# A change to a kernel

A Trainium2 kernel in raw Bass. Each change is traced through the code before it is run; then its result is given, and at the end why.

## The inputs

From the reference program:

~~~python
kernel_name = 'mk_hybrid_d2_jaxref_r8_bd36d2'
~~~

The reference program's inputs, by name, type and shape:

~~~text
L0_attn_a_hidden_states: float32 [16, 256, 128]
L0_attn_a_Wq: float32 [1024, 128]
L0_attn_a_bq: float32 [1024]
L0_attn_a_Wk: float32 [1024, 128]
L0_attn_a_bk: float32 [1024]
L0_attn_a_Wv: float32 [1024, 128]
L0_attn_a_bv: float32 [1024]
L0_attn_a_Wo: float32 [128, 1024]
L0_attn_a_bo: float32 [128]
L0_attn_b_w_qkv: float32 [128, 384]
L0_attn_b_w_out: float32 [128, 128]
L0_ffn_w_gate: int32 [384, 128]
L0_ffn_w_up: int32 [384, 128]
L0_ffn_w_down: int32 [128, 384]
L1_attn_a_w_attn: float32 [384, 128]
L1_attn_a_w_proj: float32 [128, 128]
L1_attn_b_Wq: float32 [128, 128]
L1_attn_b_bq: float32 [128]
L1_attn_b_Wk: float32 [128, 128]
L1_attn_b_bk: float32 [128]
L1_attn_b_Wv: float32 [128, 128]
L1_attn_b_bv: float32 [128]
L1_attn_b_Wo: float32 [128, 128]
L1_attn_b_bo: float32 [128]
L1_attn_b_U: float32 [8, 8]
L1_attn_b_V: float32 [8, 8]
L1_ffn_w_gate: float32 [352, 128]
L1_ffn_w_up: float32 [352, 128]
L1_ffn_w_down: float32 [128, 352]
~~~

## The kernel

This version passes the check below. Parts that the changes do not touch are left out, as marked.

~~~python
from contextlib import ExitStack
import concourse.bass as bass
import numpy as np
from concourse import mybir
F32 = mybir.dt.float32
F32R = mybir.dt.float32r
BF16 = mybir.dt.bfloat16
I32 = mybir.dt.int32
ACT = mybir.ActivationFunctionType
ALU = mybir.AluOpType
AX = mybir.AxisListType
P = 128
SEQS, TOK, DIM = 16, 256, 128
TILES = TOK // P
BATCH = SEQS
RING = 2
FIRST = 2
HEADS = 16
BIG_D = 64
BIG = HEADS * BIG_D
CHUNKS = BIG // P
# ... lines 22 to 32 left out
EPS = 1e-5
# ... lines 34 to 36 left out
GROUPS = 4
AHEAD = {"band": None, "causal": "ffn0", "chunk": "ffn0", "lowrank": "ffn1", "end": "ffn1"}
# ... lines 39 to 41 left out
UNITS = [(kind, b) for kind in (*ATTENTIONS, "end") for b in range(BATCH)]
SCORE_FILLS = {"band": 6, "causal": 6, "chunk": 2, "lowrank": 8}
EXP_FILLS = {"band": 2, "causal": 2, "chunk": 1, "lowrank": 2}
EXP_GROUPS = {"band": 4, "causal": 4, "chunk": 2, "lowrank": 4}
# ... lines 46 to 49 left out
def norm_steps(ahead):
    quantised = [("xq", i) for i in range(len(XQ_OPS))] if ahead == "ffn1" else []
    return [("xn", bool(ahead)), *quantised, ("xT", bool(ahead)), ("low", bool(ahead))]
def forward_steps(kind):
# ... lines 54 to 66 stand in the diff
            if j >= CAST_LAG:
                steps.append(("cast", j - CAST_LAG))
        return steps + [("v", 0), ("v", 1)]
    return steps + [("qk", 0), ("rope",), ("cast", 0), ("cast", 1), ("stack",), ("v", 0)]
def maxima_steps(kind):
    return [("score", i) for i in range(SCORE_FILLS[kind])] + [("parts",)] * (kind != "end")
def back_steps(kind):
    steps = [("nm",)]
    for g in range(EXP_GROUPS[kind] + 1):
        if g < EXP_GROUPS[kind]:
            steps += [("S", g, f) for f in range(EXP_FILLS[kind])]
        if g:
            steps.append(("V", g - 1))
# ... lines 80 to 94 stand in the diff
        "xT": [("pe", 0.22)],
        "low": [("act", 0.28), ("dve", 0.34)],
        "ffn": [("pe", 0.65), ("act", 0.91)] if i == 3 else [("pe", 0.97), ("act", 0.36)] if fp4
        else [("pe", 0.95), ("act", 0.49)] if i == 1 else [("pe", 0.48), ("act", 0.28)],
# ... lines 99 to 105 stand in the diff
        "qk": [("pe", 0.72), ("act", 0.85)] if big else [("pe", 0.72 if low else 1.43)],
        "rope": [("dve", 0.8)] if low else [("dve", 1.3), ("pool", 1.25)],
        "cast": [("act", 0.52)] if big else [("act", 0.52), ("pool", 1.1)],
# ... lines 109 to 112 left out
        "stack": [("sp", 7.6)],
        "v": [("pe", 1.4), ("act", 0.92)] if big else [("pe", 0.67), ("act", 0.28)],
        "score": [("pe", {"band": 0.78, "causal": 0.56 if i > 1 else 0.77, "chunk": 0.3, "lowrank": 0.24}.get(kind)), ("dve", 1.13)],
        "parts": [("pool", 1.0)],
        "nm": [("pe", 0.12), ("act", 0.28)],
        "S": [("pe", {"band": 0.99 if narrow else 1.74, "causal": 0.55 if narrow else 0.8, "chunk": 0.52, "lowrank": 0.48}.get(kind)),
              ("act", 0.49 if narrow else 0.92)],
        "V": [("pe", {"band": 2.24, "causal": 0.79, "chunk": 0.61, "lowrank": 1.13}.get(kind))]
        + ([("act", 0.77 if i == GROUPS - 1 else 0.49)] if big else [("act", 0.92)] * (step == LAST_V.get(kind))),
        "den": [("pe", 0.22), ("dve", 1.22)],
        "rden": [("pe", 0.12), ("act", 0.28)],
# ... lines 124 to 130 stand in the diff
    same = u and AHEAD[UNITS[u - 1][0]] == AHEAD[kind]
    if eng == "pe":
        if name == "fp4t":
            yield u, ("fp4q", step[1]), "dve"
        if name == "xT":
            yield u, ("xq", 1) if step[1] and AHEAD[kind] == "ffn1" else ("xn", step[1]), "pool"
# ... lines 137 to 140 left out
        if name == "down":
# ... lines 142 to 170 left out
    if eng == "dve":
# ... lines 172 to 189 left out
        if name == "sum" and step[1] >= 2:
            yield u, ("sum", step[1] - 2), "pool"
        elif name == "sum" and u:
            yield u - 1, ("sum", CHUNKS - 2 + step[1]), "pool"
        if name == "rope":
            yield u, ("qk", 0), "pe"
            if u > BATCH:
                yield u - 1, ("cast", 1), "pool"
        if step == ("score", 0) and u >= 2:
            yield u - 2, ("parts",), "pool"
# ... lines 200 to 205 stand in the diff
            yield u - 1, ("cos", CHUNKS - 2 + step[1]), "pool"
        if name == "low":
            yield u, ("xT", step[1]), "pe"
        if name == "cast" and kind == "band":
            yield u, ("sum", step[1]), "pool"
            if step[1] == 0 and u:
                yield u - 1, ("score", SCORE_FILLS["band"] - 1), "pe"
        elif step == ("cast", 0):
            yield u, ("rope",), "dve" if kind == "lowrank" else "pool"
            if u > BATCH:
                yield u - 1, ("stack",), "sp"
        elif step == ("cast", 1):
            yield u, ("cast", 0), "pool"
        if name == "v" and u == BATCH:
            yield u, ("clear",), "pool"
        elif name == "v" and u >= RING:
            yield u - RING, LAST_V[UNITS[u - RING][0]], "pe"
        if name == "S" and step[1] >= 2:
            yield u, ("V", step[1] - 2), "pe"
        elif name == "S" and u:
# ... lines 226 to 232 stand in the diff
                yield (u - 1, ("xq", 0), "dve") if step[1] and same and AHEAD[kind] == "ffn1" else (u - 1, ("xT", step[1]), "pe")
        if name == "parts":
# ... lines 235 to 253 left out
    if eng == "sp" and name == "stack":
        yield u, ("cast", 1), "pool"
        if u == BATCH:
            yield u, ("zero",), "pool"
        if u >= BATCH + RING:
# ... lines 259 to 261 left out
BACK_FILLS = ("nm", "S", "den", "rden", "scale", "ctx", "ctxT", "out")
FRONT_FILLS = ("xT", "ffn", "down", "qk", "v", "score", "fp4t")
ENGINES = ("pe", "act", "dve", "pool", "sp")
STAGES = ("tail", "finish", "forward", "operands", "maxima", "back")
SETTLE = {"pe": 0.18, "act": 0.12, "dve": 0.1, "pool": 0.08, "sp": 4.0}
WAKE = {"pe": 0.05, "act": 0.03, "dve": 0.03, "pool": 0.07, "sp": 0.1}
# ... lines 268 to 303 stand in the diff
        return kind != "band"
    if name == "qk":
        return kind in ("band", "lowrank")
    if name == "ffn":
        return step[1] == 2 and AHEAD[kind] == "ffn0"
    return name in ("xT", "down", "nm", "den", "rden", "ctx", "ctxT", "out")
def released_by(u, step):
    name, small = step[0], UNITS[u][0] != "band"
    if name in ("xT", "down"):
        return u, ({"xT": "low", "down": "res"}[name], *step[1:]), "dve"
# ... lines 314 to 320 left out
def queued():
    stages = {stage: [] for stage in STAGES}
    for u, (kind, _) in enumerate(UNITS):
        if kind != "band":
            stages["forward"] += [(u, step) for step in forward_steps(kind)]
            stages["finish"] += [(u, step) for step in finish_steps(kind)]
# ... lines 327 to 335 left out
    for stage, steps in stages.items():
        for u, step in steps:
            before_this = None
            for eng, time in work(UNITS[u][0], step):
                waits = [*needs(u, step, eng)] + [before_this] * (before_this is not None)
                queues[stage, eng].append((u, step, time, waits))
                before_this = (u, step, eng)
    earlier = {(u, step, eng): waits + [(*q[i - 1][:2], eng)] * (i > 0)
               for (_, eng), q in queues.items() for i, (u, step, _, waits) in enumerate(q)}
# ... lines 345 to 358 left out
def make_plan():
# ... lines 360 to 365 left out
    while left:
# ... lines 367 to 370 left out
        for eng in ENGINES:
            best = None
            for stage in STAGES:
                key = stage, eng
                if heads[key] == len(queues[key]):
                    continue
                u, step, time, waits = queues[key][heads[key]]
                if key not in ready:
                    if any(w not in done for w in waits):
                        continue
                    ready[key] = max((done[w] for w in waits), default=0.0) + WAKE[eng]
# ... lines 382 to 392 left out
        _, start, key = pick
        (stage, eng), (u, step, time, _) = key, queues[key][heads[key]]
# ... lines 395 to 410 left out
        free[eng] = start + time
        done[u, step, eng] = start + time + SETTLE[eng]
        order[eng].append(("back" if stage in ("back", "tail") else "front", u, step))
    return order, slots, max(free.values())
ORDER, SLOT, MODEL_END = make_plan()
def numbered(eng, half, wanted):
    keys = [(u, step) for h, u, step in ORDER[eng] if h == half and wanted(u, step)]
    return {key: i for i, key in enumerate(keys)}
def stats_numbered(eng):
# ... lines 420 to 432 stand in the diff
    ctx = ExitStack()
    with ctx:
        def sb(name, shape, dt=F32):
            return ctx.enter_context(nc.sbuf_tensor(name, shape, dt))
        def ps(name, shape):
            return ctx.enter_context(nc.psum_tensor(name, shape, F32))
        loop_sems = []
        def sem(name, kept=False):
            s = ctx.enter_context(nc.semaphore(name))
            if not kept:
                loop_sems.append(s)
            return s
# ... lines 445 to 452 left out
        eps = sb("eps", [P, TILES])
        rope = {"band": sb("rope_band", [P, 2, TOK]), "causal": sb("rope_causal", [P, 2, TOK]),
                "chunk": sb("rope_chunk", [P, 2, TOK])}
# ... lines 456 to 458 left out
        band_o = sb("band_o", [P, CHUNKS, DIM])
        small_qkv = {n: [sb(f"{n}_qkv{i}", [P, 5, P], F32R) for i in range(2)] for n in SMALL}
        small_o = {n: sb(f"{n}_o", [P, DIM]) for n in SMALL}
        low_bias = sb("low_bias", [P, 3])
        const_row = [sb(f"const_row{i}", [1, DIM]) for i in range(2)]
        const = {n: sb(f"const_{n}", [P, DIM]) for n in CONSTANT}
        int_gu = sb("int_gu", [P, H0C, 2, P], F32R)
        int_d = sb("int_d", [P, H0C, DIM])
# ... lines 467 to 474 stand in the diff
        xn_attn = sb("xn", [P, TILES, DIM])
# ... lines 476 to 496 left out
        rden = sb("rden", [P, TILES, HEADS])
        den_sb = sb("den_sb", [P, TOK])
        small_d = sb("small_d", [P, 2, TOK])
        ctxT = sb("ctxT", [P, CHUNKS, TOK])
# ... lines 501 to 529 left out
        scratch = nc.dram_tensor("scratch", [2, TERMS, P, TOK], BF16, kind="Internal").ap()
        x0_loaded = sem("x0_loaded", kept=True)
# ... lines 532 to 538 stand in the diff
        front_full = sem("front_full")
        back_full = sem("back_full")
# ... lines 541 to 571 left out
        dve_link = sem("dve_link")
# ... lines 573 to 578 left out
        def quantise(v, link, buffers, dst, src, n, keep, which, pieces=1):
# ... lines 580 to 633 left out
        def loaded(eng, *names):
            for n in names:
                eng.wait_ge(loads[a["loads"].index(n)], 16)
        def load_tokens(sp, b, landed):
            sp.dma_start(x[:, b], a["x"][b].rearrange("(t p) c -> p t c", p=P)).then_inc(landed, 16)
        with nc.Block() as block:
            @block.sync
            def _(sp):
                for n in a["loads"]:
                    if n in targets:
                        sp.dma_start(targets[n], a[n]).then_inc(loads[a["loads"].index(n)], 16)
# ... lines 645 to 651 left out
            def _(pool):
# ... lines 653 to 666 left out
            def _(act):
                loaded(act, "band_qk_a")
                nc.scalar.activation(qk_half(0, 0), st_qk[0], ACT.Copy).then_inc(set_high, 1)
                loaded(act, "band_v")
                nc.scalar.activation(band_v[0][:], st_v, ACT.Copy).then_inc(set_high, 1)
                loaded(act, "band_qk_b")
                nc.scalar.activation(qk_half(0, 1), st_qk[1], ACT.Copy).then_inc(set_high, 1)
                loaded(act, "small")
                for i, n in enumerate(("causal", "chunk")):
                    nc.scalar.activation(small_qkv[n][0][:], st_small[:, i], ACT.Copy).then_inc(set_high, 1)
# ... lines 677 to 679 left out
            def _(dve):
                linked = [0]
                def link(ins):
                    linked[0] += 1
                    ins.then_inc(dve_link, 1)
                    dve.wait_ge(dve_link, linked[0])
# ... lines 686 to 703 left out
                link(nc.vector.tensor_copy(small_o["lowrank"][:], slots[:, 0, 512:512 + P]))
# ... lines 705 to 707 left out
                for i in range(2):
                    nc.vector.tensor_tensor(const_row[i][:], slots[0:1, 1, 512 * i:512 * i + P], st_bo[:, i], ALU.add).then_inc(set_dve, 1)
# ... lines 710 to 713 left out
            def _(pe):
# ... lines 715 to 752 left out
        def released(eng, u, step):
            eng.wait_ge(slot_free[SLOT[u, step][1]], SLOT[u, step][2] + 1)
# ... lines 755 to 765 left out
        with nc.Block() as block:
            @block.sync
            def _(sp):
                def front_half(u, step):
                    kind, b = UNITS[u]
                    if kind == "end" and step == ("res",):
                        sp.wait_ge(x_final, b + 1)
                        sp.dma_start(out[b].rearrange("(t p) c -> p t c", p=P), x[:, b]).then_inc(stored, 16)
# ... lines 774 to 776 left out
                    sp.wait_ge(split_done, s + 1)
                    if s:
                        sp.wait_ge(stack_loaded, 64 * s)
# ... lines 780 to 782 left out
                    for t, n in ((0, 3), (3, 2), (5, 1)):
                        sp.dma_start(scratch[1, t:t + n].rearrange("t p n -> p t n"),
                                     parts[:, 0:n, 1, :]).then_inc(scratch_written, 16)
                    sp.wait_ge(scratch_written, WRITES * (s + 1))
                    sp.wait_ge(back_full, last_exp(max(u - RING, BATCH - RING) if s < RING else u - RING) + 1)
                    sp.wait_ge(stack_zeroed, 1)
                    for qk in range(2):
                        rows = scratch[qk].rearrange("t (d h) n -> (t d) h n", h=HEADS)
                        for half in range(2):
                            sp.dma_start(stack[qk][64 * half:64 * half + KROWS, b % RING],
                                         rows[:, half::2, :]).then_inc(stack_loaded, 16)
                walk("sp", front_half, None)
# ... lines 795 to 804 stand in the diff
                    linked[0] += 1
                    ins.then_inc(pool_link, 1)
                    pool.wait_ge(pool_link, linked[0])
                def norm(u, ahead):
                    b = UNITS[u][1]
                    xn = xn_ffn if ahead else xn_attn
                    if ahead and u == BATCH:
                        pool.wait_ge(pv_done, gbase[BATCH - RING + 1])
                    elif ahead and qbase[u]:
                        pool.wait_ge(xq_scaled, qbase[u])
                    elif u > BATCH * ahead:
# ... lines 816 to 823 stand in the diff
                    last = SCORE_FILLS[UNITS[u][0]] - 1
                    for i in range(max(0, last - SLOTS + 1), last + 1):
# ... lines 826 to 830 left out
                    link(nc.gpsimd.tensor_copy(p1, twice(src)))
                    link(nc.gpsimd.tensor_tensor(rest, src, p1[:, :, 0, :], ALU.subtract))
                    link(nc.gpsimd.tensor_copy(p2, twice(rest)))
                    nc.gpsimd.tensor_tensor(p3, twice(rest), p2, ALU.subtract).then_inc(nm_ready, 1)
                def clear_values():
                    pool.wait_ge(pv_done, gbase[BATCH])
                    link(nc.gpsimd.memset(small_va, 0.0))
                    nc.gpsimd.memset(small_va[:, :, :, :, SD:SD + 1].rearrange("p b t h d -> p (b t h) d"), 1.0).then_inc(values_clear, 1)
# ... lines 839 to 844 stand in the diff
                    if step == ("parts",):
                        negated_maxima(u)
                    if step == ("rope",) and kind != "lowrank":
                        pool.wait_ge(rope_ready, 2 * (sbase[u] + 1))
                        nc.gpsimd.tensor_tensor(small_r, small_r, small_d[:], ALU.add).then_inc(rot_ready, 1)
                    if step == ("bias",):
                        pool.wait_ge(xn_ready, 2 * (XN_NO[u, False] + 1))
                        nc.gpsimd.tensor_tensor(x[:, b], x[:, b], const[kind][:].unsqueeze(1).to_broadcast([P, TILES, DIM]),
                                                ALU.add).then_inc(const_added, 1)
                    if step == ("clear",):
                        clear_values()
                    if step == ("zero",):
                        pool.wait_ge(back_full, last_exp(BATCH - RING) + 1)
# ... lines 858 to 870 left out
                    if step[0] == "cos":
# ... lines 872 to 876 left out
                        nc.gpsimd.tensor_tensor(rope_part[:, c % 2, 0], biased[:, c % 2], rope["band"][:, 0:1, :].to_broadcast([P, 2, TOK]),
                                                ALU.mult).then_inc(cosine_ready, 1)
                    if step[0] == "sum":
# ... lines 880 to 886 left out
                        nc.gpsimd.tensor_tensor(band_r[:, b % RING, j], part[:, 0], part[:, 1], ALU.add).then_inc(band_sum, 1)
                    if kind in SMALL and step == ("cast", 0):
# ... lines 889 to 891 left out
                        nc.gpsimd.tensor_tensor(small_d[:], small_r, parts[:, 0], ALU.subtract).then_inc(rest1, 1)
                    if kind in SMALL and step == ("cast", 1):
                        s = sbase[u]
                        pool.wait_ge(cast2, s + 1)
# ... lines 896 to 907 stand in the diff
                    copy((xT_ffn if ahead else xT_attn)[0][:], slot(u, ("xT", ahead))[:, 0:TOK]).then_inc(xh_ready, 1)
                def ffn(u, i):
                    kind = AHEAD[UNITS[u][0]]
                    n, F = FRONT_NO[u, ("ffn", i)], slot(u, ("ffn", i))
                    if i < 3:
                        act.wait_ge(front_full, n + 1)
                        if kind == "ffn0":
# ... lines 915 to 917 left out
                            nc.scalar.activation(dst, gate, ACT.Tanh, scale=0.5 / 127.0).then_inc(th_ready, 1)
                        else:
                            nc.scalar.activation(th[i - 1][:, 0:HID1], F[:, 0:HID1], ACT.Tanh, scale=0.5).then_inc(th_ready, 1)
# ... lines 921 to 927 left out
                             F[0:H1C[2], :, 2 * P:3 * P]).then_inc(free_sem(u, ("ffn", i)), 1)
# ... lines 929 to 934 stand in the diff
                        high_part(u, step[1])
                    if kind == "band" and name == "qk":
# ... lines 937 to 941 left out
                        for qk in range(2):
                            nc.scalar.activation(biased[:, c % 2, qk], slot(u, step)[:, TOK * qk:TOK * (qk + 1)], ACT.Identity,
                                                 bias=bias_qk[:, j, qk:qk + 1]).then_inc(biased_ready, 1)
# ... lines 945 to 966 left out
                    if kind in SMALL and name == "v":
                        n = FRONT_NO[u, step]
                        act.wait_ge(front_full, n + 1)
                        if u == BATCH:
# ... lines 971 to 974 left out
                             slot(u, step)[:, 0:TOK].rearrange("p (t h d) -> p t h d", t=TILES, d=SD)).then_inc(free_sem(u, step), 1)
# ... lines 976 to 981 stand in the diff
                        copy((nmT if name == "nm" else rdT)[:], slot(u, step).bitcast(BF16)[:, 0:TOK]).then_inc(free_sem(u, step), 1)
                    if name == "S":
# ... lines 984 to 988 left out
                        nc.scalar.activation(probs[:, g % 2, step[2], :, 0:width],
                                             slot(u, step).rearrange("p (a n) -> p a n", a=2)[:, :, 0:width],
                                             ACT.Exp, scale=(BIG_D if kind == "band" else SD) ** -0.5).then_inc(free_sem(u, step), 1)
                    if name == "V":
# ... lines 993 to 996 left out
                        if kind == "band":
                            copy(ctxT[:, 2 * g:2 * g + 2, :], ctx_ps[:, 0, :].rearrange("p (c n) -> p c n", c=2)).then_inc(ctx_free, 1)
# ... lines 999 to 1003 left out
                        else:
                            copy(ctxT[:, 0:4, :].rearrange("p (a g) n -> p a (g n)", a=2), ctx_ps[:]).then_inc(ctx_free, 1)
                    if name == "ctxT":
                        n = BACK_NO[u, step]
                        act.wait_ge(back_full, n + 1)
                        copy(ctxT[:, 4, :], slot(u, step)[:, 0:TOK]).then_inc(free_sem(u, step), 1)
                walk("act", front_half, back_half)
            @block.vector
            def _(dve):
                linked = [0]
                def link(ins):
# ... lines 1015 to 1027 stand in the diff
                        dve.wait_ge(xq_ready, qbase[u])
                    quantise(nc.vector, link, tokens_q, None, xn_ffn.rearrange("p t c -> p (t c)"), TILES * DIM, 1.0, XQ_OPS[0])
                    dve.sem_inc(xq_scaled, 1)
                def low_part(u, ahead):
                    hi, lo = xT_ffn if ahead else xT_attn
                    dve.wait_ge(xh_ready, LOW_NO[u, ahead] + 1)
                    nc.vector.tensor_tensor(lo[:], slot(u, ("xT", ahead))[:, 0:TOK], hi[:], ALU.subtract).then_inc(free_sem(u, ("xT", ahead)), 1)
                def ffn(u, i):
# ... lines 1036 to 1040 left out
                    elif u == BATCH:
                        dve.wait_ge(band_sum, BATCH * CHUNKS)
                    else:
                        released(dve, u - 1, ("ffn", 2))
                        if AHEAD[UNITS[u - 1][0]] == "ffn0":
                            dve.wait_ge(front_full, FRONT_NO[u - 1, ("down",)] + 1)
# ... lines 1047 to 1056 left out
                    nc.vector.tensor_tensor(h_out, g_out, up, ALU.mult).then_inc(free_sem(u, ("ffn", i)), 1)
                def quantise_hidden(u, i):
# ... lines 1059 to 1063 left out
                    quantise(nc.vector, link, hidden_q, None, h1.rearrange("p t c -> p (t c)"), TILES * HID1, 0.5, QUANT_OPS[i])
                    if i == 1:
                        dve.sem_inc(hq_scaled, 1)
                def down(u):
                    n, b = FRONT_NO[u, ("down",)], UNITS[u][1]
                    dve.wait_ge(front_full, n + 1)
                    xb = x[:, b].rearrange("p t c -> p (t c)")
                    scale = 0.5 / 127.0 ** 3 if AHEAD[UNITS[u][0]] == "ffn0" else 0.5
                    nc.vector.scalar_tensor_tensor(xb, slot(u, ("down",))[:, 0:TOK], scale, xb, ALU.mult, ALU.add).then_inc(free_sem(u, ("down",)), 1)
                    released(dve, u, ("down",))
# ... lines 1074 to 1080 stand in the diff
                    t, h, heads, width = score_part(UNITS[u][0], step[1])
                    if u >= 2 and step[1] == 0:
# ... lines 1083 to 1087 left out
                def three_parts(out3, src, rest, done):
# ... lines 1089 to 1091 left out
                    link(nc.vector.tensor_copy(p1, twice(src)))
                    link(nc.vector.tensor_tensor(rest, src, p1[:, :, 0, :], ALU.subtract))
                    link(nc.vector.tensor_copy(p2, twice(rest)))
                    nc.vector.tensor_tensor(p3, twice(rest), p2, ALU.subtract).then_inc(done, 1)
                def front_half(u, step):
# ... lines 1097 to 1102 left out
                    if name == "xq" and step[1] == 0:
# ... lines 1104 to 1115 stand in the diff
                        j = step[1]
# ... lines 1117 to 1120 left out
                        for qk in range(2):
                            nc.vector.scalar_tensor_tensor(
                                sine_part[:, qk, :], slot(u, ("qk", j))[:, TOK * qk:TOK * (qk + 1)],
                                bias_qk[:, j, qk:qk + 1], rope["band"][:, 1, :], ALU.add, ALU.mult).then_inc(sine_ready, 1)
                        dve.wait_ge(sine_ready, 2 * (c + 1))
                        dve.sem_inc(free_sem(u, ("qk", j)), 1)
# ... lines 1127 to 1134 left out
                    if name == "rope":
# ... lines 1136 to 1139 left out
                        if kind == "lowrank":
# ... lines 1141 to 1143 left out
                            dve.sem_inc(free_sem(u, ("qk", 0)), 1)
                            dve.sem_inc(rot_ready, 1)
                        else:
                            F = slot(u, ("qk", 0)).rearrange("p (qk rot c) -> p rot qk c", qk=2, rot=2)
                            for i, products in enumerate((small_r, small_d[:])):
                                nc.vector.tensor_tensor(products, F[:, i], twice(rope[kind][:, i]), ALU.mult).then_inc(rope_ready, 1)
                            dve.wait_ge(rope_ready, 2 * (sbase[u] + 1))
                            dve.sem_inc(free_sem(u, ("qk", 0)), 1)
                    if name == "score":
                        maxima(u, step)
                    if name == "fp4q":
# ... lines 1155 to 1160 left out
                        quantise(nc.vector, link, weight_q, piece, piece, 3 * P if i < 2 else HID1, 1.0, range(9)).then_inc(weights_quantised, 1)
                    if name == "fp4t":
# ... lines 1163 to 1165 left out
                        if i < 2:
                            link(nc.vector.tensor_copy(fp4_gu[0][:, i, :], F[:, 0:HID1]))
                            nc.vector.tensor_tensor(fp4_gu[1][:, i, :], F[:, 0:HID1], fp4_gu[0][:, i, :], ALU.subtract).then_inc(free_sem(u, step), 1)
# ... lines 1169 to 1171 left out
                def back_half(u, step):
                    kind, b = UNITS[u]
                    name = step[0]
                    if name == "den":
                        n = BACK_NO[u, step]
                        dve.wait_ge(back_full, n + 1)
                        den = slot(u, step)[:, 0:TOK].rearrange("p (t j r) -> p t j r", t=TILES, j=4)[:, :, :, 0:GROUPS]
                        nc.vector.reciprocal(rden[:].rearrange("p t (g j) -> p t j g", g=GROUPS), den).then_inc(free_sem(u, step), 1)
                        released(dve, u, step)
                        three_parts(rd3, rden[:], nmx_r[:], rden_ready)
                    if name == "scale":
# ... lines 1183 to 1185 left out
                        nc.vector.tensor_tensor(part, slot(u, step).rearrange("p (c n) -> p c n", c=2)[:, :, 0:TOK], part, ALU.mult).then_inc(free_sem(u, step), 1)
                    if name == "ctx":
# ... lines 1188 to 1190 left out
                        link(nc.vector.reciprocal(rden[:, t, :], view[:, :, SD]))
                        nc.vector.tensor_tensor(ctxn[:, t, :].rearrange("p (h d) -> p h d", d=SD), view[:, :, 0:SD],
                                                rden[:, t, :].unsqueeze(2).to_broadcast([P, HEADS, SD]), ALU.mult).then_inc(free_sem(u, step), 1)
                    if name == "out":
                        n = BACK_NO[u, step]
                        if kind in CONSTANT:
                            dve.wait_ge(const_added, kbase[u] + 1)
                        dve.wait_ge(back_full, n + 1)
# ... lines 1199 to 1205 stand in the diff
                def mm(o, lhsT, rhs, start=True, stop=True, shared=False):
                    return nc.tensor.matmul(o, lhsT, rhs, start=start, stop=stop, skip_group_check=shared)
# ... lines 1208 to 1225 left out
                def transposed_norm(u, ahead):
# ... lines 1227 to 1229 left out
                    else:
                        pe.wait_ge(xn_ready, 2 * (XN_NO[u, ahead] + 1))
# ... lines 1232 to 1260 left out
                def down(u):
# ... lines 1262 to 1312 left out
                def row_scores(u, step):
# ... lines 1314 to 1324 left out
                    for h in range(h0, h0 + heads):
                        at = (h - h0) // 2 * width
                        o = bank(F, h)[:, at:at + width]
                        if kind == "band":
                            rows = slice(64 * (h % 2), 64 * (h % 2) + 64)
                            q, key = band_rb[rows, h // 2, 0], band_rb[rows, h // 2, 1]
                        else:
                            rows, hp = half_of(h)
                            q, key = stack[0][rows, b % RING, hp], stack[1][rows, b % RING, hp]
# ... lines 1334 to 1340 left out
                def scores(u, step):
                    kind, b = UNITS[u]
                    _, g, f = step
# ... lines 1344 to 1358 left out
                    for pair in zip(heads[0::2], heads[1::2]):
                        at = (pair[0] - heads[0]) // 2 * width
                        for h in pair:
                            if kind == "band":
                                rows = slice(64 * (h % 2), 64 * (h % 2) + 64)
                                q, key = band_r[rows, b % RING, h // 2, 0], band_r[rows, b % RING, h // 2, 1]
                            else:
                                rows, hp = half_of(h)
                                q, key = stack[0][rows, b % RING, hp], stack[1][rows, b % RING, hp]
# ... lines 1368 to 1560 left out
~~~

## The check

Each version is built for the chip and then run in the instruction-level simulator with its race detector on. The run must end, and the outputs must be finite and agree with the reference within bounds. A version can fail by a data race, a semaphore race, a deadlock, NaN or inf, wrong values, a read of memory that it has not written, or a refusal by the build. The simulator fills memory that was never written with NaN and refuses most reads of bytes that still belong to an earlier tile.

## Change 1, to the kernel above

~~~diff
--- before.py
+++ after.py
@@ -54,13 +54,13 @@
     return norm_steps(AHEAD[kind]) + [("ffn", 1), ("hid", 1), ("ffn", 2), ("hid", 2)]
 def finish_steps(kind):
     steps = [*(("quant", i) for i in range(len(QUANT_OPS))), ("ffn", 3)] if AHEAD[kind] == "ffn1" else []
-    return steps + [("down",), ("res",)]
+    return steps + [("down",), ("res",)] + [("var", False)] * (kind != "end")
 def operand_steps(kind):
     steps = norm_steps(None)
     if kind in CONSTANT:
         steps.insert(1, ("bias",))
     if kind == "band":
-        steps.insert(0, ("st",))
+        steps[0:0] = [("st",), ("var", False)]
         for j in range(CHUNKS + CAST_LAG):
             if j < CHUNKS:
                 steps += [("qk", j), ("sin", j), ("cos", j), ("sum", j)]
@@ -80,15 +80,16 @@
     return steps
 def tail_steps(kind):
     if kind == "band":
-        return [("den",), ("rden",), *(("scale", g) for g in range(GROUPS)), ("out",)]
-    return [("ctx", 0), ("ctx", 1), ("ctxT",), ("out",)]
+        return [("den",), ("rden",), *(("scale", g) for g in range(GROUPS)), ("out",), ("var", True)]
+    return [("ctx", 0), ("ctx", 1), ("ctxT",), ("out",), ("var", True)]
 def work(kind, step):
     name, i = step[0], step[-1] if len(step) > 1 else 0
     big, low, fp4 = kind == "band", kind == "lowrank", AHEAD[kind] == "ffn1"
     first = step[-1] == 0
     narrow = name == "S" and kind in ("band", "causal") and not first
     return {
-        "st": [("dve", 1.0), ("pool", 0.85)],
+        "st": [("act", 0.7), ("pool", 0.27)],
+        "var": [("act", 0.7), ("pool", 1.05)],
         "xn": [("pool", 0.8)],
         "xq": [[("dve", 1.94)], [("pool", 2.17)]][i % 2] if name == "xq" else [],
         "bias": [("pool", 0.75)],
@@ -99,7 +100,7 @@
         "hid": [("dve", 0.99 if fp4 else 1.32 if i == 1 else 0.79)],
         "quant": [[("dve", 1.48)], [("dve", 1.93)], [("pool", 4.84)]][i % 3] if name == "quant" else [],
         "down": [("pe", 1.34)],
-        "res": [("dve", 0.34), ("sp", 0.5)] if kind == "end" else [("dve", 1.35), ("pool", 0.85)],
+        "res": [("dve", 0.34), ("sp", 0.5)] if kind == "end" else [("dve", 0.36), ("act", 0.7), ("pool", 0.27)],
         "sin": [("dve", 0.85)],
         "cos": [("pool", 1.3)],
         "sum": [("dve", 0.74), ("pool", 1.21)],
@@ -124,7 +125,7 @@
         "scale": [("pe", 0.22), ("dve", 0.61)],
         "ctx": [("pe", 0.44), ("dve", 0.49)],
         "ctxT": [("pe", 0.22), ("act", 0.28)],
-        "out": [("pe", 3.7 if big else 0.5), ("dve", 1.35), ("pool", 0.85)],
+        "out": [("pe", 3.7 if big else 0.5), ("dve", 0.36), ("act", 0.7), ("pool", 0.27)],
     }[name]
 def needs(u, step, eng):
     kind, name = UNITS[u][0], step[0]
@@ -200,6 +201,8 @@
         if name == "out" and kind in CONSTANT:
             yield u, ("bias",), "pool"
     if eng == "act":
+        if name == "var":
+            yield u, ("out",) if step[1] else ("st",) if kind == "band" else ("res",), "pool"
         if kind == "band" and name == "qk" and step[1] >= 2:
             yield u, ("cos", step[1] - 2), "pool"
         elif kind == "band" and name == "qk" and u:
@@ -226,7 +229,7 @@
             yield u - 1, ("V", EXP_GROUPS[UNITS[u - 1][0]] - 2 + step[1]), "pe"
     if eng == "pool":
         if name == "xn":
-            yield (u - BATCH, ("out",), "pool") if step[1] else (u, ("st",) if kind == "band" else ("res",), "pool")
+            yield (u - BATCH, ("var", True), "pool") if step[1] else (u, ("var", False), "pool")
             if step[1] and u == BATCH:
                 yield BATCH - RING, LAST_V["band"], "pe"
             elif u > BATCH * step[1]:
@@ -268,36 +271,39 @@
 HALVES_SWAPPED = [(i + 16) % 32 for i in range(32)]
 LEAD = {
     "pe": {
-        "tail": {"band": -0.181, "causal": 0.211, "chunk": -0.624, "lowrank": 30.842},
-        "finish": {"causal": 24.547, "chunk": -0.484, "lowrank": 0.317, "end": 0.071},
-        "forward": {"causal": -0.087, "chunk": -0.054, "lowrank": -0.14, "end": 0.117},
-        "operands": {"band": -0.036, "causal": 43.838, "chunk": 9.009, "lowrank": 57.929},
-        "maxima": {"band": -0.053, "causal": 0.159, "chunk": 2.772, "lowrank": -0.533},
-        "back": {"band": 0.122, "causal": -0.15, "chunk": -1.439, "lowrank": -0.418},
+        "tail": {"band": 0.0, "causal": 0.0, "chunk": 0.0, "lowrank": 0.0, "end": 0.0},
+        "finish": {"band": 0.0, "causal": 0.0, "chunk": 0.0, "lowrank": 0.0, "end": 0.0},
+        "forward": {"band": 0.0, "causal": 0.0, "chunk": 0.0, "lowrank": 0.0, "end": 0.0},
+        "operands": {"band": 0.0, "causal": 0.0, "chunk": 0.0, "lowrank": 0.0, "end": 0.0},
+        "maxima": {"band": 0.0, "causal": 0.0, "chunk": 0.0, "lowrank": 0.0, "end": 0.0},
+        "back": {"band": 0.0, "causal": 0.0, "chunk": 0.0, "lowrank": 0.0, "end": 0.0},
     },
     "act": {
-        "tail": {"band": 27.299, "causal": -7.961, "chunk": -0.315, "lowrank": 7.35},
-        "finish": {"lowrank": 13.171, "end": 46.586},
-        "forward": {"causal": 38.525, "chunk": 1.487, "lowrank": 24.367, "end": -1.044},
-        "operands": {"band": -0.084, "causal": -0.578, "chunk": 1.958, "lowrank": -2.254},
-        "back": {"band": -0.72, "causal": -0.046, "chunk": -24.516, "lowrank": -25.517},
+        "tail": {"band": 0.0, "causal": 0.0, "chunk": 0.0, "lowrank": 0.0, "end": 0.0},
+        "finish": {"band": 0.0, "causal": 0.0, "chunk": 0.0, "lowrank": 0.0, "end": 0.0},
+        "forward": {"band": 0.0, "causal": 0.0, "chunk": 0.0, "lowrank": 0.0, "end": 0.0},
+        "operands": {"band": 0.0, "causal": 0.0, "chunk": 0.0, "lowrank": 0.0, "end": 0.0},
+        "maxima": {"band": 0.0, "causal": 0.0, "chunk": 0.0, "lowrank": 0.0, "end": 0.0},
+        "back": {"band": 0.0, "causal": 0.0, "chunk": 0.0, "lowrank": 0.0, "end": 0.0},
     },
     "dve": {
-        "tail": {"band": 27.331, "causal": -18.292, "chunk": 3.69, "lowrank": 24.723},
-        "finish": {"causal": -13.857, "chunk": -1.046, "lowrank": -8.067, "end": 2.233},
-        "forward": {"causal": 9.142, "chunk": -0.116, "lowrank": -0.566, "end": 2.069},
-        "operands": {"band": -44.201, "causal": 21.23, "chunk": -0.803, "lowrank": 57.046},
-        "maxima": {"band": 7.214, "causal": 11.021, "chunk": 26.922, "lowrank": 24.769},
+        "tail": {"band": 0.0, "causal": 0.0, "chunk": 0.0, "lowrank": 0.0, "end": 0.0},
+        "finish": {"band": 0.0, "causal": 0.0, "chunk": 0.0, "lowrank": 0.0, "end": 0.0},
+        "forward": {"band": 0.0, "causal": 0.0, "chunk": 0.0, "lowrank": 0.0, "end": 0.0},
+        "operands": {"band": 0.0, "causal": 0.0, "chunk": 0.0, "lowrank": 0.0, "end": 0.0},
+        "maxima": {"band": 0.0, "causal": 0.0, "chunk": 0.0, "lowrank": 0.0, "end": 0.0},
+        "back": {"band": 0.0, "causal": 0.0, "chunk": 0.0, "lowrank": 0.0, "end": 0.0},
     },
     "pool": {
-        "tail": {"band": 3.079, "causal": -24.546, "chunk": -9.491, "lowrank": -20.859},
-        "finish": {"causal": -45.82, "chunk": -10.64, "lowrank": -9.416, "end": -4.387},
-        "forward": {"causal": -30.611, "chunk": 29.139, "lowrank": -1.604, "end": 10.999},
-        "operands": {"band": -7.914, "causal": -22.093, "chunk": 26.823, "lowrank": 19.366},
-        "maxima": {"band": 18.491, "causal": 11.081, "chunk": 40.808, "lowrank": 46.72},
+        "tail": {"band": 0.0, "causal": 0.0, "chunk": 0.0, "lowrank": 0.0, "end": 0.0},
+        "finish": {"band": 0.0, "causal": 0.0, "chunk": 0.0, "lowrank": 0.0, "end": 0.0},
+        "forward": {"band": 0.0, "causal": 0.0, "chunk": 0.0, "lowrank": 0.0, "end": 0.0},
+        "operands": {"band": 0.0, "causal": 0.0, "chunk": 0.0, "lowrank": 0.0, "end": 0.0},
+        "maxima": {"band": 0.0, "causal": 0.0, "chunk": 0.0, "lowrank": 0.0, "end": 0.0},
+        "back": {"band": 0.0, "causal": 0.0, "chunk": 0.0, "lowrank": 0.0, "end": 0.0},
     },
 }
-PER_UNIT = 0.0348
+PER_UNIT = 0.005
 def narrow(kind, step):
     name = step[0]
     if name == "v":
@@ -420,13 +426,19 @@
     keys = [(u + BATCH * (step == ("out",)), step == ("out",)) for _, u, step in ORDER[eng]
             if step in (("st",), ("out",)) or step == ("res",) and UNITS[u][0] != "end"]
     return {key: i for i, key in enumerate(keys)}
+def vars_numbered(eng):
+    keys = [(u + BATCH * step[1], step[1]) for _, u, step in ORDER[eng] if step[0] == "var"]
+    return {key: i for i, key in enumerate(keys)}
 FRONT_NO = numbered("pe", "front", lambda u, step: step[0] in FRONT_FILLS)
 BACK_NO = numbered("pe", "back", lambda u, step: step[0] in BACK_FILLS)
 XN_NO = {(u, step[1]): i for (u, step), i in numbered(
     "pool", "front", lambda u, step: step[0] == "xn").items()}
 LOW_NO = {(u, step[1]): i for (u, step), i in numbered("act", "front", lambda u, step: step[0] == "low").items()}
-VAR_NO = stats_numbered("dve")
-RSTD_NO = stats_numbered("pool")
+ADD_NO = stats_numbered("dve")
+SUM_NO = stats_numbered("act")
+MEAN_NO = stats_numbered("pool")
+SQUARE_NO = vars_numbered("act")
+RSTD_NO = vars_numbered("pool")
 def before(u, count):
     return sum(count.get(kind, 0) for kind, _ in UNITS[:u])
 def build(nc, a, out):
@@ -467,8 +479,10 @@
         fp4_gu = [sb(f"fp4_gu{i}", [P, 2, HID1], F32R) for i in range(2)]
         fp4_d = sb("fp4_d", [P, 3, DIM])
         x = sb("x", [P, BATCH, TILES, DIM])
-        stats6 = sb("stats6", [P, TILES, 6])
-        mean_var = sb("mean_var", [P, BATCH, TILES, 2])
+        unread = sb("unread", [P, TILES, DIM])
+        sums = sb("sums", [P, BATCH, TILES])
+        squares = sb("squares", [P, BATCH, TILES])
+        neg_mean = sb("neg_mean", [P, BATCH, TILES])
         var_eps = sb("var_eps", [P, BATCH, TILES])
         rstd = sb("rstd", [P, BATCH, TILES])
         fp4_raw = sb("fp4_raw", [P, 6 * P + HID1])
@@ -532,7 +546,10 @@
         x_loaded = sem("x_loaded", kept=True)
         x_final = sem("x_final")
         stored = sem("stored")
-        var_ready = sem("var_ready")
+        sum_added = sem("sum_added")
+        sum_ready = sem("sum_ready")
+        mean_ready = sem("mean_ready")
+        square_ready = sem("square_ready")
         rstd_ready = sem("rstd_ready")
         xn_ready = sem("xn_ready")
         const_added = sem("const_added")
@@ -795,10 +812,14 @@
                 sp.wait_ge(stored, 16 * BATCH)
             @block.gpsimd
             def _(pool):
+                def mean(u, ahead):
+                    b = UNITS[u][1]
+                    pool.wait_ge(sum_ready, 2 * (SUM_NO[u, ahead] + 1))
+                    nc.gpsimd.tensor_scalar(neg_mean[:, b], sums[:, b], -1.0 / DIM, None, ALU.mult).then_inc(mean_ready, 1)
                 def root(u, ahead):
                     b = UNITS[u][1]
-                    pool.wait_ge(var_ready, 2 * (VAR_NO[u, ahead] + 1))
-                    link(nc.gpsimd.tensor_tensor(var_eps[:, b], mean_var[:, b, :, 1], eps[:], ALU.add))
+                    pool.wait_ge(square_ready, 2 * (SQUARE_NO[u, ahead] + 1))
+                    link(nc.gpsimd.tensor_scalar(var_eps[:, b], squares[:, b], 1.0 / DIM, EPS, ALU.mult, ALU.add))
                     nc.gpsimd.tensor_tensor(rstd[:, b], var_eps[:, b], minus_half[:], ALU.pow).then_inc(rstd_ready, 1)
                 linked = [0]
                 def link(ins):
@@ -816,8 +837,8 @@
                         pool.wait_ge(front_full, FRONT_NO[u - 1, ("xT", ahead)] + 1)
                     pool.wait_ge(rstd_ready, RSTD_NO[u, ahead] + 1)
                     for t in range(TILES):
-                        nc.gpsimd.tensor_scalar(xn[:, t, :], x[:, b, t, :], mean_var[:, b, t, 0:1],
-                                                rstd[:, b, t:t + 1], ALU.subtract, ALU.mult).then_inc(xn_ready, 1)
+                        nc.gpsimd.tensor_scalar(xn[:, t, :], x[:, b, t, :], neg_mean[:, b, t:t + 1],
+                                                rstd[:, b, t:t + 1], ALU.add, ALU.mult).then_inc(xn_ready, 1)
                 def negated_maxima(u):
                     def twice(v):
                         return v.unsqueeze(2).to_broadcast([P, TILES, 2, HEADS])
@@ -839,6 +860,8 @@
                 def front_half(u, step):
                     kind, b = UNITS[u]
                     if step == ("st",) or kind not in ("band", "end") and step == ("res",):
+                        mean(u, False)
+                    if step == ("var", False):
                         root(u, False)
                     if step[0] == "xn":
                         norm(u, step[1])
@@ -896,12 +919,40 @@
                         nc.gpsimd.tensor_tensor(parts[:, 2], small_d[:], parts[:, 1], ALU.subtract).then_inc(split_done, 1)
                 def back_half(u, step):
                     if step == ("out",):
+                        mean(u + BATCH, True)
+                    if step == ("var", True):
                         root(u + BATCH, True)
                 walk("pool", front_half, back_half)
             @block.scalar
             def _(act):
                 def copy(dst, src):
                     return nc.scalar.activation(dst, src, ACT.Copy)
+                made = {"sum": 0, "square": 0}
+                def unread_free():
+                    if made["sum"]:
+                        act.wait_ge(sum_ready, 2 * made["sum"])
+                    if made["square"]:
+                        act.wait_ge(square_ready, 2 * made["square"])
+                def token_sums(u, ahead):
+                    b = UNITS[u][1]
+                    if UNITS[u][0] != "band":
+                        act.wait_ge(sum_added, ADD_NO[u, ahead] + 1)
+                    elif b == 0:
+                        act.wait_ge(x0_loaded, 16 * FIRST)
+                    elif b == FIRST:
+                        act.wait_ge(x_loaded, 16 * (BATCH - FIRST))
+                    unread_free()
+                    made["sum"] += 1
+                    for t in range(TILES):
+                        nc.scalar.activation(unread[:, t], x[:, b, t, :], ACT.Copy, accum_out=sums[:, b, t:t + 1]).then_inc(sum_ready, 1)
+                def token_squares(u, ahead):
+                    b = UNITS[u][1]
+                    act.wait_ge(mean_ready, MEAN_NO[u, ahead] + 1)
+                    unread_free()
+                    made["square"] += 1
+                    for t in range(TILES):
+                        nc.scalar.activation(unread[:, t], x[:, b, t, :], ACT.Square, bias=neg_mean[:, b, t:t + 1],
+                                             accum_out=squares[:, b, t:t + 1]).then_inc(square_ready, 1)
                 def high_part(u, ahead):
                     n = FRONT_NO[u, ("xT", ahead)]
                     act.wait_ge(front_full, n + 1)
@@ -929,6 +980,10 @@
                 def front_half(u, step):
                     kind, b = UNITS[u]
                     name = step[0]
+                    if name == "st" or name == "res":
+                        token_sums(u, False)
+                    if name == "var":
+                        token_squares(u, False)
                     if name == "ffn":
                         ffn(u, step[1])
                     if name == "low":
@@ -976,6 +1031,10 @@
                 def back_half(u, step):
                     kind, b = UNITS[u]
                     name = step[0]
+                    if name == "out":
+                        token_sums(u + BATCH, True)
+                    if name == "var":
+                        token_squares(u + BATCH, True)
                     if name in ("nm", "rden"):
                         n = BACK_NO[u, step]
                         act.wait_ge(back_full, n + 1)
@@ -1015,13 +1074,6 @@
                     linked[0] += 1
                     ins.then_inc(dve_link, 1)
                     dve.wait_ge(dve_link, linked[0])
-                def stats(b):
-                    for t in range(TILES):
-                        linked[0] += 1
-                        nc.vector.bn_stats(stats6[:, t, :], x[:, b, t, :]).then_inc(dve_link, 1)
-                    dve.wait_ge(dve_link, linked[0])
-                    for t in range(TILES):
-                        nc.vector.bn_aggr(mean_var[:, b, t, :], stats6[:, t, :]).then_inc(var_ready, 1)
                 def quantise_tokens(u):
                     dve.wait_ge(xn_ready, 2 * (XN_NO[u, True] + 1))
                     if qbase[u]:
@@ -1074,7 +1126,7 @@
                     if UNITS[u][0] == "end":
                         dve.sem_inc(x_final, 1)
                     else:
-                        stats(b)
+                        dve.sem_inc(sum_added, 1)
                 def twice(table):
                     return table.unsqueeze(1).to_broadcast([P, 2, TOK])
                 def maxima(u, step):
@@ -1104,12 +1156,6 @@
                         quantise_tokens(u)
                     if name == "res":
                         down(u)
-                    if name == "st":
-                        if b == 0:
-                            dve.wait_ge(x0_loaded, 16 * FIRST)
-                        if b == FIRST:
-                            dve.wait_ge(x_loaded, 16 * (BATCH - FIRST))
-                        stats(b)
                     if name == "low":
                         low_part(u, step[1])
                     if name == "sin":
@@ -1199,7 +1245,7 @@
                         xb = x[:, b].rearrange("p t c -> p (t c)")
                         nc.vector.tensor_tensor(xb, slot(u, step)[:, 0:TOK], xb, ALU.add).then_inc(free_sem(u, step), 1)
                         released(dve, u, step)
-                        stats(b)
+                        dve.sem_inc(sum_added, 1)
                 walk("dve", front_half, back_half)
             @block.tensor
             def _(pe):
~~~

### Trace

1. The hunks in order.
 - Steps: `("var", False)` joins `finish_steps` and `operand_steps`, `("var", True)` joins `tail_steps`.
 - `work`: `st`, `res` and `out` move statistics from dve to act and pool; `var` runs on act, then pool.
 - `needs`: act `var` and pool `xn` get new predecessors.
 - `LEAD` becomes zeros for four engines, and `PER_UNIT` becomes 0.005.
 - Numberings: `ADD_NO`, `SUM_NO`, `MEAN_NO`, `SQUARE_NO`, `RSTD_NO`; `VAR_NO` goes.
 - Buffers: `stats6` and `mean_var` go; `unread`, `sums`, `squares`, `neg_mean` come. Semaphores: `var_ready` goes; `sum_added`, `sum_ready`, `mean_ready`, `square_ready` come.
 - pool gets `mean`, a new `root`, and `norm` with `neg_mean` and `ALU.add`; act gets `token_sums` and `token_squares`; dve loses `stats` and the load waits, and signals `sum_added`.

2. Numbering of the sums. Does `ADD_NO`, taken from dve, count `st` steps that dve no longer runs? `"st": [("act", 0.7), ("pool", 0.27)]` keeps `st` out of `ORDER["dve"]`, so only `out` and non-end `res` are numbered. dve increments at exactly those two places: `dve.sem_inc(sum_added, 1)` in `down` under `else`, and in `out`. The first such step gives value 1, and act waits for `ADD_NO + 1` = 1. There are 64 `out` and 48 non-end `res`, so the last value is 112. The band branch of `token_sums` takes no `ADD_NO`, and `out` calls it with `u + BATCH`, whose kind is never band. A missing key cannot arise.

3. Does `sum_added` fire before x is written? The increment is a sequencer operation on dve, and such an operation waits only for dispatch. In both places `released(dve, u, ...)` stands before it, and waits for the slot semaphore that the x-writing instruction increments through `then_inc(free_sem(...), 1)`. The write has finished.

4. x loads. Band `b == 0` waits `x0_loaded` for 32, which is the full total for batches 0 and 1. `b == FIRST` waits 16*14 = 224 on `x_loaded`, the total for the other 14. All the `st` steps lie in one act queue in order of b, so b = 1 and b = 3 to 15 follow the waits. dve lost its own waits; does its `out` write x unordered with the load? Its chain is act sum, pool mean, act square, pool root, `xn`, pe, and then `out`, which waits `back_full`; the load is ordered before it.

5. pool `mean` for the first unit waits `sum_ready >= 2*(0+1)`, and the two tile activations each add 1. For the tenth act sum, index 9, the value is 20. `SUM_NO` follows act's own order, over all of `st`, `out` and non-end `res`: 16+64+48 = 128 pairs, 256 at the end. `token_squares` waits `mean_ready >= MEAN_NO + 1`, one increment per mean in pool order. `root` waits `2*(SQUARE_NO + 1)`; `vars_numbered` uses `u + BATCH * step[1]`, which gives `(u+16, True)` or `(u, False)`, the same keys as the callers. There are 16 band, 48 finish and 64 tail `var` steps, again 128. A single engine increments each semaphore, so no foreign increment fills a count.

6. `unread` is written by every sum and every square. Could a later activation overlap an earlier one? The first call has both counts zero and writes `unread[:, 0]` and `unread[:, 1]`, which are disjoint. A second sum has `made["sum"]` = 1 and waits `sum_ready >= 2`. The first square also waits 2. The count is raised before the loop but after `unread_free()`, so the call never waits on itself. At the last call the wait covers all earlier pairs. No circular wait and no unordered overwrite follows.

7. Reuse of the small buffers for one b, say b = 0 with u = 0, then 16.
 - `sums[:, 0]` is rewritten by act at `out`. Its reader is pool's `mean`, and act has waited `mean_ready` in the preceding square.
 - `neg_mean[:, 0]` is rewritten by pool at `out`. The earlier readers are act's Square and pool's `xn`. The new `mean` waits for the new sums, and those were issued after `unread_free` waited for all earlier squares. The `xn` reads came before the pe and dve work that led to `sum_added`.
 - `squares[:, 0]` is read by the linked `tensor_scalar` in `root`, whose completion precedes `rstd_ready`, `xn` and everything up to the next `mean_ready`.
 - `var_eps` and `rstd` sit behind the same chain.

8. Writers of x against act's new reads. Does the pool `bias` step, which adds `const` into x, race with Square? It waits `xn_ready`; `norm` waited `rstd_ready`, and `root` waited `square_ready`, so both squares are done. dve's `down` for `u = 16` comes after the ahead `xn`, which is after `var True` of unit 0. For unit 16 the next read follows `sum_added`. These orders hold through semaphores, not through queue order.

9. pool's own read-after-write: `norm` reads `neg_mean` that pool wrote. The Trainium skill page "GPSIMD Engine Reference" warns that consecutive Pool instructions are not a barrier between cores. Here each core reads its own partitions, and the round trip `mean_ready`, Square, `square_ready` also lies between. `var_eps` is covered by `link`. `link` and `linked` are defined after `root` but before any call.

10. Arithmetic. `neg_mean = -sum/128`; Square with that bias gives (x - mean)², summed into `squares`; `squares/128 + EPS` is the biased variance plus eps. `norm` computes `(x + neg_mean) * rstd`. This matches the old mean and variance path, and the sign flip is matched by `ALU.add`. Does the accumulator start from stale contents, since `sums` is never cleared? The Trainium skill's ScalarE pages give an accumulator output that adds along the free dim; they do not say that memory is read first. The operand is an output of the instruction, so it is taken as overwritten.

11. Legality. Act reads SBUF x in fp32, writes SBUF, and takes a `[P, 1]` bias `neg_mean[:, b, t:t + 1]`. Copy carries no bias. `tensor_scalar` on pool uses SBUF operands and immediates only; the one with second scalar `None` has a single operator. Space grows by 1024 + 3*128 - 48 - 256 = 1104 bytes per partition; the rest of the total cannot be formed.

12. The plan. Can a `needs` entry name a step that no engine runs? `var` on act waits `out`, `st` or `res` on pool, all present: band has `st`, the others `res`, and `end` has no `var`. pool `xn` waits `("var", True)` of `u - BATCH`, or `("var", False)` of u, and both exist. `released_by` still names `res` on dve, which remains. Each real wait between engines of the new functions, the load waits apart, is a planned edge: act to pool inside `st`, dve to act to pool inside `res` and `out`, pool to act to pool around `var`. The emitted order is then a topological order for them.

13. Zero `LEAD` changes the order and slot choice. The printed `needs` are enforced in `make_plan` by `any(w not in done for w in waits)`, whatever the priorities. Every stage key for four engines is in the new table, `maxima` for act included. Lines 172 to 189, 314 to 320 and 382 to 392 are left out; whether some edge missing there was hidden by the old tuning stays open.

14. Weighing. No printed line gives a fault. The riskiest new access is Square reading x and `neg_mean` while pool and dve later overwrite them. It is closed by `pool.wait_ge(square_ready, 2 * (SQUARE_NO[u, ahead] + 1))`, with `unread_free()` before the next sums. The remaining risk is the new schedule meeting an unplanned wait, a deadlock, or a race there. The forecast is a pass.

Verdict before the run: it passes the check (chance of passing: 80 in 100).

### Result

The version passed the check.

## Why change 1 passed

A near version deadlocked:

~~~text
DeadlockException: Deadlock detected!
simulate(): machine quiescent with 12 timeline(s) still parked — deadlock:
  Core 0: ACT waits for PL, PL waits for ACT.
  Core 0: ACT is stuck at I-6527 (EventSemaphore, just before kernel.py:952): mean_ready (Sem106) is 32 and must be >= 34. PL I-2282 (TensorScalarPtr, kernel.py:816) would add 1, but PL is stuck at it; 95 more instructions would add to it.
  Core 0: PL is stuck at I-2282 (TensorScalarPtr, kernel.py:816): sum_ready (Sem105) is 66 and must be >= 68. ACT I-6533 (Activation, kernel.py:945) would add 1, but comes 4 instructions after I-6527, where ACT is stuck; 189 more instructions would add to it.
[cut]
~~~

From that version to this one:

~~~diff
--- before.py
+++ after.py
@@ -202,4 +202,6 @@
             yield u, ("bias",), "pool"
     if eng == "act":
+        if name == "var":
+            yield u, ("out",) if step[1] else ("st",) if kind == "band" else ("res",), "pool"
         if kind == "band" and name == "qk" and step[1] >= 2:
             yield u, ("cos", step[1] - 2), "pool"
~~~

The most delicate place is the cross-engine loop between sums, means and squares. On act, `token_squares` waits `act.wait_ge(mean_ready, MEAN_NO[u, ahead] + 1)`, a cumulative count in pool's order. On pool, `mean` waits `pool.wait_ge(sum_ready, 2 * (SUM_NO[u, ahead] + 1))`, cumulative in act's order. Each queue is in order, so the plan must place a square on act only after its mean is planned on pool.

The line that does so is `yield u, ("out",) if step[1] else ("st",) if kind == "band" else ("res",), "pool"` under `if name == "var":`. `make_plan` skips a step while `any(w not in done for w in waits)`, so the mean, every mean before it on pool, and the sums that those need are already placed.

The near version lacks only those two lines. Its ACT stopped with `mean_ready` 32 against 34, so the square needed the mean numbered 33 from zero. PL was stuck at mean 32, with `sum_ready` 66 against 68, so it needed sum 33. That sum comes 4 instructions after the blocked ACT wait: the square had been queued ahead of it. Each engine waited for the other.

The rule comes from the code's waits and planner, and the message confirms the cycle.

On a chip. No chip run of this version is shown, and a pass in the simulator leaves that open.

The trace in hindsight. The forecast was right. Step 12 decided it: it lists "pool to act to pool around `var`" among the planned edges and concludes that the emitted order is topological, which is what the near version lost. It did not single that line out; the closing step named another access as riskiest, Square's reads against later overwrites.



Step 10 guessed that `accum_out` overwrites memory; the pass supports that in the simulator only. Step 13 left open whether left-out edges would fail under the zero `LEAD`; the pass settles that for this schedule in the simulator. Step 4 rested on the left-out calls of `load_tokens`. Step 11 could not form the space total; the build accepted it.

To carry over. When work is split into new steps of a planned order with cumulative semaphore waits, check that each run-time wait between engines has a matching edge in the planner, or is implied by one, since without it an engine's queue can place the waiter ahead of work that its producer needs.
